# A change to a kernel

A Trainium2 kernel in raw Bass. Each change is traced through the code before it is run; then its result is given, and at the end why.

## The inputs

The reference program's inputs, by name, type and shape:

~~~text
L0_attn_x: float32 [2, 2048, 512]
L0_attn_norm_w: float32 [512]
L0_attn_norm_b: float32 [512]
L0_attn_x_proj_w: float32 [256, 512]
L0_attn_dt_proj_w: float32 [512, 128]
L0_attn_dt_proj_b: float32 [512]
L0_attn_A_log: float32 [512, 64]
L0_attn_D_param: float32 [512]
L0_attn_out_proj_w: float32 [512, 512]
L0_ffn_wa: float32 [512, 16]
L0_ffn_rg: float32 [16, 512, 256]
L0_ffn_rgb: float32 [16, 256]
L0_ffn_rw1: float32 [16, 512, 256]
L0_ffn_rb1: float32 [16, 256]
L0_ffn_rw2: float32 [16, 256, 512]
L0_ffn_rb2: float32 [16, 512]
L0_ffn_sg: float32 [2, 512, 256]
L0_ffn_sgb: float32 [2, 256]
L0_ffn_sw1: float32 [2, 512, 256]
L0_ffn_sb1: float32 [2, 256]
L0_ffn_sw2: float32 [2, 256, 512]
L0_ffn_sb2: float32 [2, 512]
~~~

## The kernel

This version passes the check below. Parts that the changes do not touch are left out, as marked.

~~~python
import itertools
from contextlib import ExitStack
import concourse.bass as bass
from concourse import mybir
F32 = mybir.dt.float32
U32 = mybir.dt.uint32
ALU = mybir.AluOpType
ACT = mybir.ActivationFunctionType
AX = mybir.AxisListType.X
P = 128
DIM = 512
G = DIM // P
T = 512
TS = T // P
BATCH, SEQ = 2, 2048
CPB = SEQ // T
CHUNKS = BATCH * CPB
TILES = CHUNKS * TS
NS = 64
RANK = 128
E, SH, F, TOPK = 16, 2, 256, 2
ITEMS = E + SH
FT = F // P
NPI = 4
ITERS = NS // NPI
BPC = 10
BLOCKS = BPC * CHUNKS
assert RANK == 2 * NS == P
assert BLOCKS >= TOPK * TILES + E - 1 and BPC + SH <= ITERS
NB = BPC // 2
EPS = 1e-5
UNITS = NS * G
HEAD = 4
AS = (3, 1, 2)
NA = len(AS)
# ... lines 36 to 90 stand in the diff
            self.order.append(turn)
            if kind == "gelu":
                q, place = divmod(latest[0] * 4 + latest[1] - 1 + gap, 4)
                assert q < NS
                self.act.setdefault((q, place + 1), []).append(turn)
                product = max(product, (q + 1, 0))
                continue
            at = free + gap
            for k in range(SIZE[kind]):
                self.pe.setdefault(at + k // dense, []).append((turn, k))
            last = self.end[turn] = at + (SIZE[kind] - 1) // dense
            free = last + 1
            q, j = divmod(last, 3)
            place = ((q, 2), (q, 3), (q + 1, 1))[j]
            if kind in BY_DVE:
                self.dve.setdefault((q, j + 2), []).append(turn)
# ... lines 107 to 115 stand in the diff
                self.sp.setdefault(q + 1, []).append(("wd", *turn))
                self.sp.setdefault(q + 2, []).append(("yo", *turn))
            if kind == "rgate" or kind in ("gate", "up") and turn[2] == FT - 1:
                self.sp.setdefault(q + 1, []).append(turn)
# ... lines 120 to 125 left out
            later = (2, "f"), (q + 1, "xT"), (9, "xn"), (self.end["s", TS - 1] // 3 + 2, "s")
        for at, what in later:
            self.sp.setdefault(at, []).append((what,))
# ... lines 129 to 149 stand in the diff
        if turn[0] == "gelu":
            begin, size = gated % RING, top - gated
            PIECES[c, turn] = [(a, b) for a, b in ((begin, min(begin + size, RING)), (0, begin + size - RING)) if a < b]
            count += len(PIECES[c, turn])
            for v in range(gated, top):
                GELUS[v] = count
# ... lines 156 to 162 stand in the diff
    def dram(name, shape, dt=F32):
        return nc.dram_tensor(name, shape, dt, kind="Internal").ap()
    xn_dram = dram("xn_scratch", [BATCH * SEQ, DIM])
    s_dram = dram("s_scratch", [BATCH * SEQ + T, DIM])
# ... lines 167 to 174 left out
    with ExitStack() as ctx:
        def sb(name, shape, dt=F32):
            return ctx.enter_context(nc.sbuf_tensor(name, shape, dt))
        def sem(name):
            return ctx.enter_context(nc.semaphore(name))
        xpw_sb = sb("xpw_sb", [P, G, RANK + 2 * NS])
        dtw_sb = sb("dtw_sb", [P, DIM])
# ... lines 182 to 189 left out
        eye_sb = sb("eye_sb", [P, P])
        tri_sb = sb("tri_sb", [P, P])
        ones_sb = sb("ones_sb", [P, P])
        iota_sb = sb("iota_sb", [P, P])
        gu = sb("gu", [P, RING, 2 * F])
# ... lines 195 to 197 left out
        swd = [sb(f"swd{e}", [P, FT, DIM]) for e in range(SH)]
        consts = (xpw_sb, xpw), (dtw_sb, dtw), (wa_sb, wa), (cols_sb, cols), (A, a_log), (eye_sb, eye), (iota_sb, iota)
        later_consts = ((ow_sb, ow), (eb_sb, eb), (eb2_sb, eb2), (tri_sb, tri), (mask_sb, mask), (tokid_sb, tokid),
# ... lines 201 to 209 stand in the diff
        zT = sb("zT", [P, G, T])
        stats = sb("stats", [P, TS, 6])
# ... lines 212 to 219 stand in the diff
        yacc = sb("yacc", [P, 2, DIM])
        ch = sb("ch", [P, NA, DIM])
        yT = gu_flat[:, G * T:2 * G * T].rearrange("p (g t) -> p g t", g=G)
# ... lines 223 to 226 left out
        hid = sb("hid", [P, SH, FT, T])
        aff = sb("aff", [P, TILES, E])
        top = sb("top", [P, TOPK, TILES])
# ... lines 230 to 239 left out
        part_f = sb("part_f", [P, 2, TOPK, TILES])
        be = sb("be", [P, 1])
        be_u = sb("be_u", [P, 1], U32)
# ... lines 243 to 250 stand in the diff
        h_b = (s_sb, wgu[:].rearrange("p a b c -> p (a b c)").rearrange("p (s d) -> p s d", s=TS))
        t_b = (zT, yT)
        x0_b = (x0T, hid[:].rearrange("p a b c -> p (a b) c"))
# ... lines 254 to 270 left out
        HT, COLS = TILES // 2, BLOCKS + 1
# ... lines 272 to 276 left out
        hT = [ctx.enter_context(nc.psum_tensor(f"hT{i}", [P, 512], F32)) for i in range(TS)]
        dA = [ctx.enter_context(nc.psum_tensor(f"dA{i}", [P, 512], F32)) for i in range(2)]
        FP = [ctx.enter_context(nc.psum_tensor(f"FP{i}", [P, 512], F32)) for i in range(2)]
        acc = {1: hT[2], 2: hT[3], 3: FP[1]}
        ffn = FP[0]
        s_bank = (hT[0], hT[1], dA[0], dA[1])
        pre_bank = [dA[0], dA[1], FP[0], FP[1]]
# ... lines 284 to 302 left out
        p1_act = sem("p1_act")
# ... lines 304 to 330 left out
        y_done = sem("y_done")
        state_done = sem("state_done")
        ycopy_done = sem("ycopy_done")
# ... lines 334 to 341 stand in the diff
        gelu_done = sem("gelu_done")
        shared_gelu = sem("shared_gelu")
        product_done = sem("product_done")
# ... lines 345 to 361 left out
        def _(sp):
# ... lines 363 to 368 left out
            for done in (*p1_out, *du_out, *xt_out, bt_out):
                sp.sem_inc(done, HEAD)
# ... lines 371 to 378 left out
            def store_b(c):
                sp.wait_ge(p1_act, c * 3 + 6)
                sp.dma_start(bt_dram[bass.ds(c * NS, NS), :], bcT[0:NS, :]).then_inc(bt_out, 16)
# ... lines 382 to 400 left out
            sp.dma_start(bt_dram[CHUNKS * NS:, :], bcT[0:NPI, :]).then_inc(bt_out, 16)
            store_du(CHUNKS - 1, 1)
            def expert(v):
                return sp.value_load(be_u[v:v + 1, 0:1], min_val=0, max_val=E - 1)
            def load_gate_up(v):
                i = expert(v)
# ... lines 407 to 419 stand in the diff
                sp.dma_start(spl[:, g, :], u_dram[c, :, g, :]).then_inc(u_in[g], 16)
            def load_d(c, g):
                sp.dma_start(sp_b[0][:, g, :], d_dram[c, :, g, :]).then_inc(d_in[g], 16)
# ... lines 423 to 426 left out
            sp.wait_ge(bt_out, CHUNKS * 16 + 16 + HEAD)
            sp.wait_ge(du_out[1], CHUNKS * 16 + HEAD)
            for j in range(NPI):
# ... lines 430 to 437 stand in the diff
                    v = block_of(what, c) + 1
                    if v < BLOCKS:
                        sp.wait_ge(bank_filled, ORD[c, what] + 1)
# ... lines 441 to 449 stand in the diff
                        v = block_of(turn, c)
                        sp.wait_ge(bank_freed, ORD[c, turn] + 1)
# ... lines 452 to 460 stand in the diff
                elif kind == "xT":
                    sp.wait_ge(bank_filled, ORD[c, ("y",) if c else ("list",)] + 1)
                    sp.dma_start(x0T[:], xt_dram[c]).then_inc(xT_in, 16)
                elif kind == "xn":
                    if c:
                        sp.wait_ge(f_out, c * 16)
                    else:
                        sp.wait_ge(bank_filled, ORD[c, ("list",)] + 1)
                    sp.dma_start(xn0[:], xn_v[c]).then_inc(n_in, 16)
                elif kind == "s" and c:
                    sp.wait_ge(bank_freed, ORD[c, ("s", TS - 1)] + 1)
                    sp.dma_start(s_v[c], s_sb[:]).then_inc(s_out, 16)
# ... lines 473 to 496 left out
            def load_s(c):
                sp.dma_start(s4[c % 3], s_v[c + 1]).then_inc(s4_in[c % 3], 16)
            sp.wait_ge(bank_filled, ORD[LAST, ("rgate", BPC - 1)] + 1)
            load_x(0)
            sp.wait_ge(f_out, LAST * 16)
            sp.wait_ge(s_out, LAST * 16)
# ... lines 503 to 505 left out
            for q in range(4):
                for what in final.sp.get(NS + q, ()):
                    task(LAST, what)
            sp.wait_ge(scan_done, CHUNKS * UNITS + HEAD)
            load_s(0)
# ... lines 511 to 520 stand in the diff
                    load_x(c + 1)
                sp.wait_ge(o4_done, c + 1)
                sp.dma_start(out_v[c], x4[c % 2]).then_inc(out_dma[c % 2], 16)
                if c + 3 < LAST:
                    load_f(c + 3)
                    load_s(c + 3)
            for s in range(TS):
                sp.wait_ge(o4_done, LAST + s + 1)
                sp.dma_start(out_v[LAST, :, s, :], x4[LAST % 2][:, s, :]).then_inc(out_dma[LAST % 2], 16)
            sp.wait_ge(out_dma[0], CHUNKS // 2 * 16)
            sp.wait_ge(out_dma[1], (CHUNKS // 2 - 1 + TS) * 16)
            sp.wait_ge(yo_out, BLOCKS * 16 + HEAD)
            for g in range(G):
                sp.wait_ge(u_in[g], CHUNKS * 16)
                sp.wait_ge(d_in[g], CHUNKS * 16)
            for j in range(NPI):
# ... lines 537 to 545 stand in the diff
            with pool.Fori(0, CHUNKS * 2) as r:
                wait_alone(pool, p1_stats, r + 1)
# ... lines 548 to 553 left out
            for i in range(2, 4):
                pool.wait_ge(later_in, 16 * len(later_consts))
                pool.wait_ge(col_done, i + 1)
                at = slice((i - 2) * HT, (i - 1) * HT)
                pool.tensor_tensor(cols_at[i], cols_at[i], tokid_sb[:, at].unsqueeze(2).to_broadcast([P, HT, COLS]),
                                   ALU.mult).then_inc(col_tok_pool, 1)
# ... lines 560 to 562 left out
            def expand(k, half):
                at = slice(half * 2, half * 2 + 2)
                pool.tensor_tensor(dbx[:, k % 2, at, :], spl[:, at, :],
                                   bbc[:, k, :].unsqueeze(1).to_broadcast([P, 2, T]), ALU.mult).then_inc(dbx_done, 1)
            for k in range(2):
                pool.wait_ge(b_in[k], 16)
                for half in range(2):
                    for g in range(half * 2, half * 2 + 2):
                        pool.wait_ge(u_in[g], 16)
# ... lines 572 to 581 stand in the diff
                    ahead = n + 2
                    if ahead < CHUNKS * NS:
                        pool.wait_ge(b_in[ahead % NPI], (ahead // NPI + 1) * 16)
                    for half in range(2):
                        if ahead < CHUNKS * NS:
# ... lines 587 to 589 left out
                            pool.wait_ge(scan_done, n * G + half * 2 + 2 + HEAD)
                            expand(ahead % NPI, half)
                        for turn in plans[c].pool.get((q, half), ()):
                            if turn[0] == "list":
                                pool.wait_ge(bank_freed, ORD[c, turn] + 1)
                                gather(0)
# ... lines 596 to 602 stand in the diff
                    pool.wait_ge(f4_done, (c - 2) * TOPK)
                for s in range(TS):
                    for j in range(TOPK):
                        tile = c * TS + s
# ... lines 607 to 612 stand in the diff
            pool.wait_ge(scan_done, CHUNKS * UNITS + HEAD)
            pool.wait_ge(state_done, CHUNKS * NS + HEAD)
# ... lines 615 to 622 left out
        def _(act):
            act.wait_ge(const_in, 16 * len(consts))
            act.activation(A[:], A[:], ACT.Exp).then_inc(a_exp, 1)
            for g in range(G):
                act.activation(dmat[:, g, :], eye_sb[:], ACT.Copy, scale=dpar[:, g:g + 1]).then_inc(dmat_done, 1)
            for done, n in ((p1_act, 3), (yo_out, HEAD), (relu_done, G),
                            (state_done, HEAD), (ch_done, NA)):
                act.sem_inc(done, n)
            def transposed(c, p, used=None):
                act.wait_ge(xt_out[p], (c - p) * 8 + HEAD)
                for g in range(G):
                    act.wait_ge(p1_tr, c * (2 * G) + (g + 1 + 2 * G))
                    act.activation(x0_b[p][:, g, :], x_bank[g][:], ACT.Copy).then_inc(p1_cp, 1)
                if used is not None:
                    act.wait_ge(u_done, used)
                for g in range(G):
                    act.wait_ge(p1_tr, c * (2 * G) + (G + g + 1 + 2 * G))
                    act.activation(t_b[p][:, g, :], pre_bank[g][:], ACT.Identity, scale=nw[:, g:g + 1],
                                   bias=nb[:, g:g + 1]).then_inc(p1_cp, 1)
            def projected(c, p):
                act.wait_ge(p1_pe, c * 4 + 1)
# ... lines 644 to 653 stand in the diff
                    act.activation(spl_b[p][:, g, :], pre_bank[g][:], ACT.Abs, bias=dtb[:, g:g + 1])\
                        .then_inc(abs_done, 1)
                    act.activation(sp_b[p][:, g, :], pre_bank[g][:], ACT.Relu, bias=dtb[:, g:g + 1])\
                        .then_inc(relu_done, 1)
            def softplus(c, p):
# ... lines 659 to 661 left out
                act.activation(spl_b[p][:], spl_b[p][:], ACT.Ln, bias=1.0).then_inc(ln_done, 1)
# ... lines 663 to 683 left out
            def keep(c, turn):
                kind, at = turn[0], turn[1:]
                act.wait_ge(bank_filled, ORD[c, turn] + 1)
                if kind == "y":
                    act.activation(zT[:, :, 0:P], ffn[:].rearrange("p (g t) -> p g t", g=G), ACT.Copy)\
                        .then_inc(bank_freed, 1)
                elif kind == "w":
                    act.activation(WT[:], ffn[0:ITEMS, :], ACT.Copy).then_inc(bank_freed, 1)
# ... lines 692 to 704 stand in the diff
                    act.activation(s_sb[:, at[0], :], ffn[:], ACT.Copy).then_inc(bank_freed, 1)
                elif kind == "gate":
                    e, f = at
# ... lines 708 to 718 stand in the diff
                if j == 0 and c:
                    act.wait_ge(bank_filled, ORD[c, ("s", TS - 1)] + 1)
# ... lines 721 to 724 left out
            def step(n):
# ... lines 726 to 735 left out
                def times_c(s):
                    act.wait_ge(hT_done, (n - 1) * TS + (1, 2, 3, 4)[(3, 0, 1, 2).index(s)] + HEAD)
                    act.wait_ge(aT_done, (n - 1) * NA + AS.index(s) + 1)
# ... lines 739 to 758 left out
                act.activation(state[:, :, q:q + 1], h[:, (n - 1) % 2, :, T - 1:T], ACT.Copy).then_inc(state_done, 1)
# ... lines 760 to 771 left out
            for turn in final.act.get((NS, 1), ()):
                keep(CHUNKS - 1, turn)
            def keep_s(s):
                if s == 0:
                    act.wait_ge(s_out, (CHUNKS - 1) * 16)
# ... lines 777 to 784 stand in the diff
            for s in range(TS):
                act.wait_ge(f4_done, LAST * TOPK + 2 + s)
                act.activation(xn0[:, s, :], xn0[:, s, :], ACT.Silu).then_inc(silu_done, 1)
        @block.vector
        def _(dve):
# ... lines 790 to 794 left out
            for done, n in ((scan_done, HEAD), (y_done, HEAD), (cc_done, 1)):
                dve.sem_inc(done, n)
            dve.wait_ge(a_exp, 1)
            dve.tensor_scalar(A[:], A[:], -1.0, None, ALU.mult).then_inc(dve_const, 1)
            dve.wait_ge(dve_const, 4)
            def norms(c, p, first=False):
                wait_alone(dve, x_in[p], (c - p) * 8 + 16)
                for r, (src, dst) in enumerate(((x_b[p], n_b[p]), (n_b[p], h_b[p]))):
                    for s in range(TS):
                        last = dve.bn_stats(stats[:, s, :], src[:, s, :])
                    last.then_inc(p1_bn, 1)
                    wait_alone(dve, p1_bn, c * 2 + r + 1)
                    for s in range(TS):
                        last = dve.bn_aggr(mv[:, s, :], stats[:, s, :])
                    last.then_inc(p1_stats, 1)
# ... lines 810 to 813 left out
                    for s in range(TS):
                        last = dve.tensor_scalar(dst[:, s, :], src[:, s, :], mv[:, s, 0:1], rstd[:, s:s + 1],
                                                 ALU.subtract, ALU.mult)
                    last.then_inc(p1_norm, 1)
                    if r == 0:
                        wait_alone(dve, p1_norm, c * 2 + 1)
            def keep_c(c):
                dve.wait_ge(p1_pe, c * 4 + 4)
                dve.tensor_copy(cc[:, bass.ds(c * TS, TS), :],
                                hT[3][:].rearrange("p (s n) -> p s n", s=TS)[:, :, NS:2 * NS]).then_inc(cc_done, 1)
            def deltas(c, p):
# ... lines 825 to 828 left out
                dve.tensor_tensor(spl_b[p][:], sp_b[p][:], t_b[p][:], ALU.mult).then_inc(u_done, 1)
# ... lines 830 to 838 left out
            def choose(c):
                at = slice(c * TS, (c + 1) * TS)
                dve.wait_ge(p1_act, c * 3 + 4)
# ... lines 842 to 909 left out
            for what, done, wide, dst in ((1, col_done, COLS, cols_at), (0, row_done, P, row_at)):
                for j in range(TOPK):
                    for half in range(2):
                        at = slice(half * HT, (half + 1) * HT)
# ... lines 914 to 916 left out
            def take(c, turn):
                kind, at = turn[0], turn[1:]
# ... lines 919 to 931 left out
            def step(n):
# ... lines 933 to 944 left out
                def y_add():
                    dve.wait_ge(hT_done, (n - 1) * TS + 2 + HEAD)
                    y, weight = yacc[:, c % 2, :], cc[:, c * TS, q:q + 1]
                    if q == 0:
                        dve.tensor_scalar(y, hT[1][:], weight, None, ALU.mult).then_inc(y_done, 1)
                    else:
                        dve.wait_ge(y_done, n - 1 + HEAD)
                        dve.scalar_tensor_tensor(y, hT[1][:], weight, y, ALU.mult, ALU.add).then_inc(y_done, 1)
# ... lines 953 to 969 left out
            def weigh(c):
# ... lines 971 to 973 left out
                else:
                    dve.wait_ge(bank_freed, ORD[LAST, ("sdown", TS - 1)] + 1)
# ... lines 976 to 985 left out
            def finish(c):
                dve.wait_ge(silu_done, c + 1)
                dve.wait_ge(s4_in[c % 3], c // 3 * 16 + 16)
                dve.tensor_tensor(s4[c % 3], s4[c % 3], f4[c % 3], ALU.mult).then_inc(g4_done, 1)
# ... lines 990 to 997 left out
            for s in range(TS):
                dve.wait_ge(silu_done, LAST + s + 1)
                dve.tensor_tensor(s_sb[:, s, :], s_sb[:, s, :], xn0[:, s, :], ALU.mult).then_inc(g4_done, 1)
            dve.wait_ge(x4_in[LAST % 2], CHUNKS // 2 * 16)
            for s in range(TS):
                dve.wait_ge(g4_done, LAST + s + 1)
                dve.tensor_tensor(x4[LAST % 2][:, s, :], x4[LAST % 2][:, s, :], s_sb[:, s, :], ALU.add).then_inc(o4_done, 1)
        @block.tensor
        def _(pe):
            pe.wait_ge(const_in, 16 * len(consts))
            pe.wait_ge(dve_const, 3)
            for done, n in ((p1_tr, 2 * G), (hT_done, HEAD), (aT_done, NA)):
                pe.sem_inc(done, n)
            def transposes(c, p):
                for r, (src, banks) in enumerate(((n_b[p], x_bank), (h_b[p], pre_bank))):
                    pe.wait_ge(p1_norm, c * 2 + r + 1)
                    if r == 0:
                        pe.wait_ge(p1_act, c * 3 + 3)
# ... lines 1016 to 1018 left out
                    for g in range(G):
                        for s in range(TS):
                            last = pe.transpose(banks[g][:, s * P:(s + 1) * P], src[:, s, g * P:(g + 1) * P], eye_sb[:])
                        last.then_inc(p1_tr, 1)
            def projections(c, p):
                xnT = t_b[p]
                pe.wait_ge(p1_cp, c * (2 * G) + G)
                for s in range(TS):
                    for k in range(G):
                        last = pe.matmul(hT[3][:, s * E:(s + 1) * E], x0_b[p][:, k, s * P:(s + 1) * P], wa_sb[:, k, :],
                                         start=(k == 0), stop=(k == G - 1))
                last.then_inc(p1_pe, 1)
                pe.wait_ge(p1_cp, c * (2 * G) + 2 * G)
                for bank, at in ((hT[0], 0), (hT[1], RANK)):
                    for k in range(G):
                        last = pe.matmul(bank[:], xpw_sb[:, k, at:at + P], xnT[:, k, :], start=(k == 0),
                                         stop=(k == G - 1))
# ... lines 1036 to 1042 stand in the diff
                    last = pe.transpose(hT[3][:, s * P:(s + 1) * P], bcT[:, s * P:(s + 1) * P], eye_sb[:])
                last.then_inc(p1_pe, 1)
            transposes(0, 0)
# ... lines 1046 to 1055 left out
            pe.wait_ge(p1_act, CHUNKS * 3 + 3)
# ... lines 1057 to 1061 left out
            def skip(bank, s, last):
# ... lines 1063 to 1066 left out
            def part(c, turn, k):
                kind, at = turn[0], turn[1:]
                last = k == SIZE[kind] - 1
                if k == 0 and ORD[c, turn]:
                    pe.wait_ge(bank_freed, ORD[c, turn])
# ... lines 1072 to 1086 left out
                elif kind == "w":
                    pe.wait_ge(w_done, 1)
                    for s in range(TS):
                        op = pe.transpose(ffn[0:ITEMS, s * P:(s + 1) * P], W[:, c * TS + s, :], eye_sb[:])
                elif kind == "tok":
                    pe.wait_ge(xg_in, block_of(turn, c) * 16 + 16)
# ... lines 1093 to 1113 stand in the diff
                        pe.wait_ge(bank_freed, ORD[c, ("y",)] + 1)
                    op = pe.matmul(ffn[:], zT[:, k, at[0] * P:(at[0] + 1) * P], ow_sb[:, k, :], start=(k == 0), stop=last)
                elif kind in ("gate", "up"):
# ... lines 1117 to 1124 stand in the diff
                        op = pe.matmul(ffn[:], WT[:, rows], eb2_sb[:], start=True, stop=False)
                    else:
                        e, f = divmod(k - 1, FT)
                        op = pe.matmul(ffn[:], hid[:, e, f, rows], swd[e][:, f, :], start=False, stop=last)
                if last:
                    op.then_inc(bank_filled, 1)
            def window(n):
# ... lines 1132 to 1140 left out
                def turn_h(to, s):
                    for g in range(G):
                        last = pe.transpose(to[:, g * P:(g + 1) * P], hb[:, g, s * P:(s + 1) * P], eye_sb[:])
                    last.then_inc(hT_done, 1)
                def gather_y(s, at):
                    for g in range(G):
                        last = pe.matmul(acc[s][:, g * P:(g + 1) * P], ch[:, s - 1, g * P:(g + 1) * P], eye_sb[:],
                                         start=(at % NS == 0 and g == 0), stop=(at % NS == NS - 1 and g == G - 1),
                                         is_transpose=True)
                    last.then_inc(aT_done, 1)
                def fresh(s, at):
                    if at % NS == 0 and at:
                        pe.wait_ge(ycopy_done, (at // NS - 1) * NA + AS.index(s) + 1)
# ... lines 1154 to 1158 left out
                for g in range(G):
                    pe.wait_ge(scan_done, n * G + g + 1 + HEAD)
                    last = pe.transpose(hT[0][:, g * P:(g + 1) * P], hb[:, g, 3 * P:4 * P], eye_sb[:])
                last.then_inc(hT_done, 1)
# ... lines 1163 to 1181 left out
            def s_part(s):
                pe.wait_ge(ycopy_done, CHUNKS * NA)
                pe.wait_ge(bank_freed, ORD[CHUNKS, ("y",)] + 1)
                for k in range(G):
                    last = pe.matmul(s_bank[s][:], zT[:, k, s * P:(s + 1) * P], ow_sb[:, k, :], start=(k == 0),
                                     stop=(k == G - 1))
                last.then_inc(s_tail, 1)
# ... lines 1189 to 1194 stand in the diff
    from concourse.bass_utils import run_bass_kernel_spmd
    v = {k.removeprefix("L0_"): np.asarray(a) for k, a in inputs.items()}
    def tiles(a):
        return a.reshape(-1, P, *a.shape[1:]).swapaxes(0, 1)
    def both(r, s):
        return np.concatenate([v["ffn_" + r], v["ffn_" + s]], 0)
# ... lines 1201 to 1206 left out
    arrays = {
# ... lines 1208 to 1211 left out
        "ow": tiles(v["attn_out_proj_w"].T),
        "cols": np.stack([v["attn_norm_w"], v["attn_norm_b"], v["attn_dt_proj_b"], v["attn_D_param"]])
        .reshape(4, G, P).transpose(2, 0, 1),
# ... lines 1215 to 1221 stand in the diff
        "iota": np.tile(np.arange(P, dtype=np.float32), (P, 1)),
        "mask": mask,
        "tokid": np.arange(BATCH * SEQ, dtype=np.float32).reshape(TILES, P).T,
# ... lines 1225 to 1227 left out
    args = [nc.dram_tensor(k, a.shape, mybir.dt.from_np(a.dtype), kind="ExternalInput").ap() for k, a in arrays.items()]
    args.append(nc.dram_tensor("out", [BATCH * SEQ, DIM], F32, kind="ExternalOutput").ap())
# ... lines 1230 to 1232 left out
~~~

## The check

Each version is built for the chip and then run in the instruction-level simulator with its race detector on. The run must end, and the outputs must be finite and agree with the reference within bounds. A version can fail by a data race, a semaphore race, a deadlock, NaN or inf, wrong values, a read of memory that it has not written, or a refusal by the build. The simulator fills memory that was never written with NaN and refuses most reads of bytes that still belong to an earlier tile.

## Change 1, to the kernel above

~~~diff
--- before.py
+++ after.py
@@ -36,55 +36,48 @@
 LAST = CHUNKS - 1
 RING = BPC + 1
 BY_DVE = ("up", "sdown", "list")
-SIZE = {"y": 1, "w": 1, "hid": 1, "rdown": FT, "tok": 1, "rgate": 1 + G, "s": G, "gate": G, "up": G, "sdown": 1 + SH * FT,
+SIZE = {"y": 1, "w": 1, "rdown": FT, "tok": 1, "rgate": G, "s": G, "gate": G, "up": G, "sdown": 1 + SH * FT,
         "skip": 1, "gelu": 0, "list": TOPK * TILES}
 FIRST = [
     (0, 4, "list"), (1, 1, "w"),
-    (6, 1, "tok", 0), (2, 1, "rgate", 0), (1, 1, "tok", 1), (2, 1, "rgate", 1), (2, 1, "tok", 2), (1, 1, "rgate", 2),
-    (2, 1, "tok", 3), (2, 1, "rgate", 3), (1, 1, "gate", 0, 0), (2, 1, "gate", 0, 1), (2, 1, "tok", 4),
-    (1, 2, "rgate", 4), (0, 1, "skip", 1), (2, 1, "gate", 1, 0), (2, 1, "gate", 1, 1), (1, 1, "tok", 5),
-    (5, 1, "gelu", 0), (2, 1, "up", 0, 0), (2, 1, "rgate", 5), (1, 1, "tok", 6), (2, 1, "up", 0, 1),
-    (2, 1, "up", 1, 0), (1, 4, "up", 1, 1), (2, 1, "rgate", 6), (2, 1, "sdown", 0), (1, 1, "tok", 7),
-    (2, 1, "rgate", 7), (2, 1, "sdown", 1), (0, 1, "skip", 2), (1, 1, "tok", 8), (2, 1, "rgate", 8),
-    (2, 1, "tok", 9), (1, 1, "rgate", 9), (0, 1, "skip", 3), (2, 1, "sdown", 2), (1, 1, "sdown", 3),
+    (6, 1, "tok", 0), (2, 1, "rgate", 0), (2, 1, "tok", 1), (2, 1, "rgate", 1), (2, 1, "tok", 2), (2, 1, "rgate", 2),
+    (2, 1, "gate", 0, 0), (2, 1, "tok", 3), (2, 1, "rgate", 3), (2, 1, "gate", 0, 1), (2, 1, "gate", 1, 0),
+    (2, 1, "tok", 4), (2, 1, "rgate", 4), (2, 1, "gate", 1, 1), (0, 1, "gelu", 0), (0, 1, "skip", 1),
+    (2, 1, "tok", 5), (2, 1, "up", 0, 0), (2, 1, "rgate", 5), (2, 1, "up", 0, 1), (2, 1, "tok", 6),
+    (2, 1, "rgate", 6), (2, 1, "up", 1, 0), (2, 1, "up", 1, 1), (2, 1, "tok", 7), (2, 1, "rgate", 7),
+    (0, 1, "skip", 2), (2, 1, "sdown", 0), (2, 1, "tok", 8), (2, 1, "rgate", 8), (0, 1, "skip", 3),
+    (2, 1, "sdown", 1), (2, 1, "sdown", 2), (2, 1, "tok", 9), (2, 1, "rgate", 9), (1, 1, "sdown", 3),
 ]
 USUAL = [
-    (0, 1, "tok", 0), (0, 1, "rgate", 0), (0, 1, "hid", 0), (1, 1, "rdown", 0), (1, 1, "y"), (0, 1, "tok", 1),
-    (0, 1, "rgate", 1), (0, 1, "hid", 1), (1, 1, "rdown", 1), (1, 1, "w"), (0, 1, "s", 0), (2, 1, "hid", 2),
-    (0, 1, "rdown", 2), (0, 1, "tok", 2), (2, 1, "s", 1), (1, 1, "s", 2), (0, 1, "s", 3), (1, 1, "rgate", 2),
-    (1, 1, "hid", 3), (0, 1, "tok", 3), (1, 1, "rgate", 3), (1, 1, "gate", 0, 0), (0, 1, "gate", 0, 1),
-    (2, 1, "tok", 4), (1, 2, "rgate", 4), (0, 1, "skip", 1), (0, 1, "gate", 1, 0), (0, 1, "rdown", 3),
-    (0, 1, "hid", 4), (0, 1, "rdown", 4), (0, 1, "gate", 1, 1), (1, 1, "tok", 5), (5, 1, "gelu", 0),
-    (2, 1, "up", 0, 0), (0, 1, "hid", 5), (1, 1, "rgate", 5), (0, 1, "tok", 6), (0, 1, "up", 0, 1),
-    (0, 1, "up", 1, 0), (1, 4, "up", 1, 1), (1, 1, "rdown", 5), (0, 1, "hid", 6), (1, 1, "rdown", 6),
-    (0, 1, "rgate", 6), (0, 1, "sdown", 0), (0, 1, "hid", 7), (3, 1, "tok", 7), (1, 1, "rgate", 7),
-    (0, 1, "sdown", 1), (0, 2, "rdown", 7), (0, 1, "skip", 2), (0, 1, "hid", 8), (0, 1, "tok", 8),
-    (1, 1, "rgate", 8), (0, 1, "rdown", 8), (2, 1, "hid", 9), (0, 1, "tok", 9), (1, 1, "rgate", 9),
-    (1, 1, "rdown", 9), (1, 1, "skip", 3), (1, 1, "sdown", 2), (0, 1, "sdown", 3),
+    (0, 1, "w"), (3, 1, "y"), (2, 1, "rdown", 0), (1, 1, "tok", 0), (0, 1, "rgate", 0), (1, 1, "s", 0),
+    (1, 1, "rdown", 1), (1, 1, "tok", 1), (0, 1, "rgate", 1), (2, 1, "s", 1), (1, 1, "s", 2), (1, 1, "rdown", 2),
+    (1, 1, "tok", 2), (0, 1, "rgate", 2), (1, 1, "s", 3), (2, 1, "gate", 0, 0), (1, 1, "rdown", 3), (1, 1, "tok", 3),
+    (0, 1, "rgate", 3), (1, 1, "gate", 0, 1), (1, 1, "gate", 1, 0), (2, 1, "rdown", 4), (1, 1, "tok", 4),
+    (0, 1, "rgate", 4), (1, 1, "gate", 1, 1), (0, 1, "gelu", 0), (0, 1, "skip", 1), (1, 1, "tok", 5),
+    (1, 1, "up", 0, 0), (2, 1, "rdown", 5), (0, 1, "rgate", 5), (1, 1, "up", 0, 1), (1, 1, "rdown", 6),
+    (1, 1, "tok", 6), (0, 1, "rgate", 6), (1, 1, "up", 1, 0), (2, 1, "up", 1, 1), (1, 1, "rdown", 7),
+    (1, 1, "tok", 7), (0, 1, "rgate", 7), (0, 1, "skip", 2), (1, 1, "sdown", 0), (1, 1, "rdown", 8),
+    (2, 1, "tok", 8), (0, 1, "rgate", 8), (0, 1, "skip", 3), (1, 1, "sdown", 1), (1, 1, "sdown", 2),
+    (1, 1, "rdown", 9), (1, 1, "tok", 9), (0, 1, "rgate", 9), (1, 1, "sdown", 3),
 ]
 FINAL = [
-    (0, 1, "y"), (2, 1, "w"), (0, 1, "hid", 0), (0, 1, "tok", 0), (0, 1, "s", 0), (0, 1, "rgate", 0), (0, 1, "s", 1),
-    (0, 1, "rdown", 0), (0, 1, "hid", 1), (0, 2, "rdown", 1), (0, 1, "tok", 1), (0, 1, "gate", 0, 0),
-    (0, 1, "hid", 2), (0, 1, "rdown", 2), (0, 1, "rgate", 1), (0, 1, "tok", 2), (0, 1, "rgate", 2), (0, 1, "hid", 3),
-    (0, 1, "rdown", 3), (0, 1, "gate", 0, 1), (0, 1, "gate", 1, 0), (0, 1, "tok", 3), (0, 1, "gate", 1, 1),
-    (0, 1, "rgate", 3), (0, 1, "tok", 4), (0, 1, "rgate", 4), (0, 1, "hid", 4), (0, 1, "rdown", 4),
-    (1, 1, "gelu", 0), (0, 1, "tok", 5), (0, 3, "s", 2), (0, 1, "hid", 5), (1, 1, "rgate", 5), (0, 1, "rdown", 5),
-    (0, 1, "hid", 6), (0, 1, "rdown", 6), (0, 1, "tok", 6), (0, 1, "rgate", 6), (0, 3, "up", 0, 0), (1, 1, "tok", 7),
-    (0, 1, "rgate", 7), (0, 1, "hid", 7), (0, 1, "rdown", 7), (0, 1, "tok", 8), (0, 2, "s", 3), (0, 1, "hid", 8),
-    (0, 1, "rgate", 8), (0, 1, "tok", 9), (0, 1, "rdown", 8), (0, 1, "up", 0, 1), (0, 1, "rgate", 9),
-    (0, 1, "hid", 9), (0, 1, "rdown", 9), (0, 2, "up", 1, 0), (1, 3, "up", 1, 1), (0, 1, "skip", 1),
-    (4, 1, "gelu", 1), (0, 2, "sdown", 0), (2, 1, "hid", 10), (0, 1, "rdown", 10), (0, 1, "hid", 11),
-    (0, 2, "rdown", 11), (0, 1, "sdown", 1), (0, 1, "hid", 12), (0, 1, "rdown", 12), (1, 1, "hid", 13),
-    (0, 1, "rdown", 13), (0, 1, "hid", 14), (0, 1, "rdown", 14), (0, 1, "sdown", 2), (0, 1, "hid", 15),
-    (0, 1, "rdown", 15), (0, 1, "hid", 16), (0, 1, "sdown", 3), (0, 1, "skip", 2), (0, 1, "rdown", 16),
-    (0, 1, "hid", 17), (1, 2, "rdown", 17), (0, 1, "hid", 18), (1, 2, "rdown", 18), (0, 1, "hid", 19),
-    (0, 1, "skip", 3), (1, 1, "rdown", 19),
+    (0, 1, "w"), (3, 1, "y"), (1, 1, "rdown", 0), (1, 1, "tok", 0), (0, 1, "rgate", 0), (1, 1, "s", 0),
+    (1, 1, "rdown", 1), (1, 1, "tok", 1), (0, 1, "rgate", 1), (0, 1, "s", 1), (1, 1, "gate", 0, 0),
+    (1, 1, "rdown", 2), (1, 1, "tok", 2), (0, 1, "rgate", 2), (1, 1, "gate", 0, 1), (0, 1, "gate", 1, 0),
+    (1, 1, "rdown", 3), (1, 1, "tok", 3), (0, 1, "rgate", 3), (1, 1, "s", 2), (1, 1, "rdown", 4), (0, 1, "tok", 4),
+    (0, 1, "rgate", 4), (1, 1, "gate", 1, 1), (0, 1, "gelu", 0), (1, 1, "s", 3), (1, 1, "tok", 5),
+    (1, 1, "up", 0, 0), (0, 1, "rdown", 5), (0, 1, "rgate", 5), (1, 1, "up", 0, 1), (1, 1, "rdown", 6),
+    (1, 1, "tok", 6), (0, 1, "rgate", 6), (1, 1, "up", 1, 0), (0, 1, "rdown", 7), (1, 1, "tok", 7),
+    (0, 1, "rgate", 7), (0, 1, "skip", 1), (1, 1, "up", 1, 1), (1, 1, "rdown", 8), (1, 1, "tok", 8),
+    (0, 1, "rgate", 8), (0, 1, "skip", 2), (0, 1, "rdown", 9), (1, 1, "tok", 9), (0, 1, "rgate", 9),
+    (1, 1, "sdown", 0), (1, 1, "rdown", 10), (0, 1, "skip", 3), (1, 1, "sdown", 1), (0, 1, "rdown", 11),
+    (1, 1, "sdown", 2), (1, 1, "rdown", 12), (1, 1, "rdown", 13), (1, 1, "sdown", 3), (0, 1, "rdown", 14),
 ]
 class Plan:
     def __init__(self, table):
         self.order, self.end = [], {}
         self.pe, self.act, self.dve, self.pool, self.sp = {}, {}, {}, {}, {}
-        free, latest, product = 0, (0, 1), (0, 0)
+        free, latest, product, freed = 0, (0, 1), (0, 0), {}
         for gap, dense, *turn in table:
             turn = tuple(turn)
             kind = turn[0]
@@ -107,9 +100,10 @@
             elif kind != "skip":
                 self.act.setdefault(place, []).append(turn)
                 latest = max(latest, place)
-            if kind == "hid":
-                self.pool.setdefault(max(product, (1, 0)), []).append(turn)
-                product = (q + 1, 0)
+            if kind == "rdown":
+                place = max(product, (at // 3 - 3, 0), (freed.get(turn[1] - 2, -1) + 1, 0))
+                self.pool.setdefault(place, []).append(turn)
+                freed[turn[1]] = q
             if kind in ("tok", "list"):
                 self.pool.setdefault((q + 1, 1), []).append(turn)
             if kind == "rdown":
@@ -129,21 +123,21 @@
 usual, final = Plan(USUAL), Plan(FINAL)
 plans = [Plan(FIRST)] + [usual] * (CHUNKS - 2) + [final]
 def block_of(turn, c):
-    return (c - (turn[0] in ("hid", "rdown"))) * BPC + turn[1]
+    return (c - (turn[0] == "rdown")) * BPC + turn[1]
 def turns(c):
     if c == CHUNKS:
-        return [("y",)]
+        return [("y",)] + [("rdown", i) for i in range(NB, BPC)]
     return [t for t in plans[c].order if t[0] not in ("skip", "gelu") and (
-        c or not (t[0] in ("y", "s") or t[0] in ("hid", "rdown") and block_of(t, c) < 0))]
+        c or not (t[0] in ("y", "s") or t[0] == "rdown" and block_of(t, c) < 0))]
 ORD = {}
 for c in range(CHUNKS + 1):
     for turn in turns(c):
         ORD[c, turn] = len(ORD)
 GELUS, GELU_OF, PIECES = {}, {}, {}
 gated, count = 0, 0
-for c in range(CHUNKS):
-    top, shared = gated, False
-    for turn in plans[c].order:
+for c in range(CHUNKS + 1):
+    top, shared = (gated if c < CHUNKS else BLOCKS), False
+    for turn in plans[c].order if c < CHUNKS else [("gelu", 0)]:
         if turn[0] == "rgate":
             top = block_of(turn, c) + 1
         shared = shared or turn == ("gate", SH - 1, FT - 1)
@@ -156,7 +150,7 @@
             gated = top
             if shared and c not in GELU_OF:
                 GELU_OF[c] = turn
-HIDDEN = {block_of(t, c): rank for (c, t), rank in ORD.items() if t[0] == "hid"}
+DOWN = {block_of(t, c): rank for (c, t), rank in ORD.items() if t[0] == "rdown"}
 def build(nc, x, xpw, dtw, wa, ow, cols, a_log, ew, eb, ebr, eb2, eye, tri, iota, mask, tokid, out):
     x_v = x.rearrange("(c s p) d -> c p s d", s=TS, p=P)
     out_v = out.rearrange("(c s p) d -> c p s d", s=TS, p=P)
@@ -201,9 +195,10 @@
                         *((swd[e], ew[E + e, :, 2 * G * F:].rearrange("p (k d) -> p k d", k=FT)) for e in range(SH)))
         nhalf = sb("nhalf", [P, TS])
         wgu = sb("wgu", [P, 2, G, F])
-        wd = sb("wd", [P, FT, DIM])
-        sw = sb("sw", [P, G, F])
-        brow = sb("brow", [1, 2 * F])
+        wd = sb("wd", [P, FT, DIM]), xpw_sb[:].rearrange("p g r -> p (g r)").rearrange("p (k d) -> p k d", k=FT)
+        drbc = sb("drbc", [P, 2, T])
+        sw = sb("sw", [P, G, F]), drbc[:].rearrange("p a t -> p (a t)").rearrange("p (k f) -> p k f", k=G)
+        bcol = sb("bcol", [P, 2, 2 * FT])
         xn0 = sb("xn0", [P, TS, DIM])
         s_sb = sb("s_sb", [P, TS, DIM])
         x0T = sb("x0T", [P, G, T])
@@ -212,8 +207,7 @@
         mv = sb("mv", [P, TS, 2])
         veps = sb("veps", [P, TS])
         rstd = sb("rstd", [P, TS])
-        drT = sb("drT", [P, T])
-        bcT = sb("bcT", [2 * NS, T])
+        drT, bcT = drbc[:, 0, :], drbc[:, 1, :]
         cc = sb("cc", [P, TILES, NS])
         sp = sb("sp", [P, G, T])
         spl = sb("spl", [P, G, T])
@@ -243,8 +237,7 @@
         tok_sb = sb("tok_sb", [P, BLOCKS + 1], U32)
         xg = sb("xg", [P, DIM])
         xgT = sb("xgT", [P, G, P])
-        hidr = sb("hidr", [P, F])
-        hidrT = sb("hidrT", [P, FT, P])
+        hidr = sb("hidr", [P, 2, FT, P])
         yo = sb("yo", [P, DIM])
         x_b = (h[:, 0], h[:, 1])
         n_b = (xn0, dbx[:, 1])
@@ -334,8 +327,9 @@
         dmat_done = sem("dmat_done")
         xT_in = sem("xT_in")
         f_out, s_out = sem("f_out"), sem("s_out")
-        gate_in, up_in, wd_in, sw_in = sem("gate_in"), sem("up_in"), sem("wd_in"), sem("sw_in")
+        gate_in, up_in, wd_in, sw_in = sem("gate_in"), sem("up_in"), [sem(f"wd_in{i}") for i in range(2)], [sem(f"sw_in{i}") for i in range(SH)]
         xg_in = sem("xg_in")
+        bias_in = [sem(f"bias_in{i}") for i in range(2)]
         yo_out = sem("yo_out")
         bank_filled = sem("bank_filled")
         bank_freed = sem("bank_freed")
@@ -407,13 +401,13 @@
                 for half, done in enumerate((gate_in, up_in)):
                     sp.dma_start(wgu[:, half], ew[bass.ds(i, 1), :, half * G * F:(half + 1) * G * F]
                                  .rearrange("o p (k f) -> (o p) k f", k=G)).then_inc(done, 16)
-                sp.dma_start(brow[:], ebr[bass.ds(i, 1), :]).then_inc(up_in, 16)
+                sp.dma_start(bcol[:, v % 2, :], ebr[bass.ds(i, 1), :, :].rearrange("o p f -> (o p) f")).then_inc(bias_in[v % 2], 16)
             def load_wd(v):
-                sp.dma_start(wd[:], ew[bass.ds(expert(v), 1), :, 2 * G * F:].rearrange("o p (k d) -> (o p) k d", k=FT))\
-                    .then_inc(wd_in, 16)
+                sp.dma_start(wd[v % 2][:], ew[bass.ds(expert(v), 1), :, 2 * G * F:].rearrange("o p (k d) -> (o p) k d", k=FT))\
+                    .then_inc(wd_in[v % 2], 16)
             def load_shared(e, half):
-                sp.dma_start(sw[:], ew[E + e, :, half * G * F:(half + 1) * G * F].rearrange("p (k f) -> p k f", k=G))\
-                    .then_inc(sw_in, 16)
+                sp.dma_start(sw[e][:], ew[E + e, :, half * G * F:(half + 1) * G * F].rearrange("p (k f) -> p k f", k=G))\
+                    .then_inc(sw_in[e], 16)
             def load_b(row, j):
                 sp.dma_start(bbc[:, j, :], bt_dram[row, :].partition_broadcast(P)).then_inc(b_in[j], 16)
             def load_u(c, g):
@@ -430,8 +424,10 @@
                 load_b(j, j)
             sp.wait_ge(be_done, 1)
             load_gate_up(0)
-            load_wd(0)
-            load_shared(0, 0)
+            for i in range(2):
+                load_wd(i)
+            for i in range(SH):
+                load_shared(i, 0)
             def task(c, what):
                 kind = what[0]
                 if kind == "rgate":
@@ -441,9 +437,9 @@
                         load_gate_up(v)
                 elif kind == "wd":
                     turn = what[1:]
-                    if (c, turn) in ORD and block_of(turn, c) + 1 < BLOCKS:
+                    if (c, turn) in ORD and block_of(turn, c) + 2 < BLOCKS:
                         sp.wait_ge(bank_filled, ORD[c, turn] + 1)
-                        load_wd(block_of(turn, c) + 1)
+                        load_wd(block_of(turn, c) + 2)
                 elif kind == "yo":
                     turn = what[1:]
                     if (c, turn) in ORD:
@@ -452,9 +448,9 @@
                         sp.dma_start(y_dram[v * P:(v + 1) * P, :], yo[:]).then_inc(yo_out, 16)
                 elif kind in ("gate", "up"):
                     e = what[1]
-                    if (c, kind, e) != (CHUNKS - 1, "up", SH - 1):
+                    if (c, kind) != (CHUNKS - 1, "up"):
                         sp.wait_ge(bank_filled, ORD[c, what] + 1)
-                        load_shared((e + 1) % SH, (kind == "up") ^ (e == SH - 1))
+                        load_shared(e, kind == "gate")
                 elif kind == "f" and c:
                     sp.wait_ge(bank_freed, ORD[c - 1, ("sdown", TS - 1)] + 1)
                     sp.dma_start(f_v[c], xn0[:]).then_inc(f_out, 16)
@@ -511,10 +507,13 @@
             load_s(1)
             sp.wait_ge(bank_filled, ORD[LAST, ("sdown", TS - 1)] + 1)
             load_x(1)
+            sp.wait_ge(bank_filled, ORD[CHUNKS, ("y",)] + 1)
+            load_s(2)
+            for i in range(NB, BPC):
+                task(CHUNKS, ("wd", "rdown", i))
+                task(CHUNKS, ("yo", "rdown", i))
             sp.wait_ge(product_done, BLOCKS)
             load_f(2)
-            sp.wait_ge(bank_filled, ORD[CHUNKS, ("y",)] + 1)
-            load_s(2)
             for c in range(LAST):
                 if c:
                     sp.wait_ge(out_dma[(c - 1) % 2], (c + 1) // 2 * 16)
@@ -537,9 +536,12 @@
                 sp.wait_ge(b_in[j], CHUNKS * ITERS * 16)
             sp.wait_ge(xg_in, BLOCKS * 16)
             sp.wait_ge(gate_in, BLOCKS * 16)
-            sp.wait_ge(up_in, BLOCKS * 32)
-            sp.wait_ge(wd_in, BLOCKS * 16)
-            sp.wait_ge(sw_in, CHUNKS * 2 * SH * 16)
+            sp.wait_ge(up_in, BLOCKS * 16)
+            for i in range(2):
+                sp.wait_ge(bias_in[i], BLOCKS // 2 * 16)
+            for i in range(2):
+                sp.wait_ge(wd_in[i], BLOCKS // 2 * 16)
+                sp.wait_ge(sw_in[i], CHUNKS * 2 * 16)
         @block.gpsimd
         def _(pool):
             pool.wait_ge(dve_const, 1)
@@ -572,10 +574,10 @@
                     expand(k, half)
             def product(v):
                 pool.wait_ge(gelu_done, GELUS[v])
-                if v:
-                    pool.wait_ge(bank_filled, HIDDEN[v - 1] + 1)
-                pool.tensor_tensor(hidr[:], gu[:, v % RING, 0:F], gu[:, v % RING, F:2 * F], ALU.mult)\
-                    .then_inc(product_done, 1)
+                if v > 1:
+                    pool.wait_ge(bank_filled, DOWN[v - 2] + 1)
+                pool.tensor_tensor(hidr[:, v % 2].rearrange("p f t -> p (f t)"), gu[:, v % RING, 0:F],
+                                   gu[:, v % RING, F:2 * F], ALU.mult).then_inc(product_done, 1)
             for c in range(CHUNKS):
                 for q in range(NS):
                     n = c * NS + q
@@ -596,7 +598,7 @@
                             elif turn[0] == "tok" and block_of(turn, c) + 1 < BLOCKS:
                                 pool.wait_ge(bank_filled, ORD[c, turn] + 1)
                                 gather(block_of(turn, c) + 1)
-                            elif turn[0] == "hid" and (c, turn) in ORD:
+                            elif turn[0] == "rdown" and (c, turn) in ORD:
                                 product(block_of(turn, c))
             def rows_of(c):
                 if c >= 3:
@@ -607,6 +609,8 @@
                         pool.indirect_dma_start(r4[c % 3][j][:, s, :], None, y_dram,
                                                 bass.IndirectOffsetOnAxis(slot_u[:, j, tile:tile + 1], 0))\
                             .then_inc(rows4[c % 3], 16)
+            for i in range(NB, BPC):
+                product(block_of(("rdown", i), CHUNKS))
             pool.wait_ge(yo_out, BLOCKS * 16 + HEAD)
             pool.wait_ge(exp_done, CHUNKS * UNITS)
             rows_of(0)
@@ -644,10 +648,10 @@
                 act.activation(aff[:, bass.ds(c * TS, TS), :], hT[3][:, 0:TS * E].rearrange("p (s e) -> p s e", s=TS),
                                ACT.Exp, scale=-1.0).then_inc(p1_act, 1)
                 act.wait_ge(p1_pe, c * 4 + 2)
-                act.activation(drT[:], hT[0][:], ACT.Copy).then_inc(p1_act, 1)
+                act.activation(drT, hT[0][:], ACT.Copy).then_inc(p1_act, 1)
                 act.wait_ge(p1_pe, c * 4 + 3)
                 act.wait_ge(bt_out, c * 16 + HEAD)
-                act.activation(bcT[:], hT[1][:], ACT.Copy).then_inc(p1_act, 1)
+                act.activation(bcT, hT[1][:], ACT.Copy).then_inc(p1_act, 1)
                 act.wait_ge(du_out[p], (c - p) * 16 + HEAD)
                 for g in range(G):
                     act.wait_ge(pre_done, c * G + g + 1)
@@ -692,13 +696,17 @@
                 elif kind == "tok":
                     act.activation(xgT[:], ffn[:].rearrange("p (k t) -> p k t", k=G), ACT.Copy).then_inc(bank_freed, 1)
                 elif kind == "rgate":
-                    act.activation(gu[:, block_of(turn, c) % RING, :], ffn[:], ACT.Copy).then_inc(bank_freed, 1)
+                    v = block_of(turn, c)
+                    act.wait_ge(bias_in[v % 2], v // 2 * 16 + 16)
+                    if v >= RING:
+                        act.wait_ge(product_done, v - RING + 1)
+                    for f in range(2 * FT):
+                        op = act.activation(gu[:, v % RING, f * P:(f + 1) * P], ffn[:, f * P:(f + 1) * P], ACT.Identity,
+                                            bias=bcol[:, v % 2, f:f + 1])
+                    op.then_inc(bank_freed, 1)
                 elif kind == "rdown":
                     act.wait_ge(yo_out, block_of(turn, c) * 16 + HEAD)
                     act.activation(yo[:], ffn[:], ACT.Copy).then_inc(bank_freed, 1)
-                elif kind == "hid":
-                    act.activation(hidrT[:], ffn[:, 0:F].rearrange("p (f t) -> p f t", f=FT), ACT.Copy)\
-                        .then_inc(bank_freed, 1)
                 elif kind == "s":
                     if at[0] == 0 and c > 1:
                         act.wait_ge(s_out, (c - 1) * 16)
@@ -708,11 +716,14 @@
                     act.activation(hid[:, e, f, :], ffn[:], ACT.Identity, bias=eb_sb[:, 0, e, f:f + 1])\
                         .then_inc(bank_freed, 1)
             def gelu(c, turn):
-                done = [t for t in plans[c].order[:plans[c].order.index(turn)] if t[0] in ("rgate", "gate")][-1]
-                act.wait_ge(bank_freed, ORD[c, done] + 1)
+                if c < CHUNKS:
+                    done = [t for t in plans[c].order[:plans[c].order.index(turn)] if t[0] in ("rgate", "gate")][-1]
+                    act.wait_ge(bank_freed, ORD[c, done] + 1)
+                else:
+                    act.wait_ge(bank_freed, ORD[LAST, ("rgate", BPC - 1)] + 1)
                 for a, b in PIECES[c, turn]:
                     act.activation(gu[:, a:b, 0:F], gu[:, a:b, 0:F], ACT.Gelu).then_inc(gelu_done, 1)
-                if GELU_OF[c] == turn:
+                if c < CHUNKS and GELU_OF[c] == turn:
                     act.activation(hid[:].rearrange("p a b c -> p (a b c)"), hid[:].rearrange("p a b c -> p (a b c)"),
                                    ACT.Gelu).then_inc(shared_gelu, 1)
             def keep_y(c, j):
@@ -777,8 +788,11 @@
                 act.wait_ge(s_tail, s + 1)
                 act.activation(s_sb[:, s, :], s_bank[s][:], ACT.Copy).then_inc(s_kept, 1)
             keep(CHUNKS, ("y",))
+            gelu(CHUNKS, ("gelu", 0))
             for s in range(TS):
                 keep_s(s)
+            for i in range(NB, BPC):
+                keep(CHUNKS, ("rdown", i))
             for c in range(LAST):
                 act.wait_ge(f4_done, c * TOPK + TOPK)
                 act.activation(f4[c % 3], f4[c % 3], ACT.Silu).then_inc(silu_done, 1)
@@ -1036,7 +1050,7 @@
                     last.then_inc(p1_pe, 1)
                 pe.wait_ge(p1_act, c * 3 + 5)
                 for g in range(G):
-                    pe.matmul(pre_bank[g][:], dtw_sb[:, g * P:(g + 1) * P], drT[:], start=True, stop=True)\
+                    pe.matmul(pre_bank[g][:], dtw_sb[:, g * P:(g + 1) * P], drT, start=True, stop=True)\
                         .then_inc(pre_done, 1)
                 pe.wait_ge(p1_act, c * 3 + 6)
                 for s in range(TS):
@@ -1093,21 +1107,18 @@
                     for g in range(G):
                         op = pe.transpose(ffn[:, g * P:(g + 1) * P], xg[:, g * P:(g + 1) * P], eye_sb[:])
                 elif kind == "rgate":
+                    half, f = divmod(k, FT)
+                    if f == 0:
+                        pe.wait_ge(up_in if half else gate_in, block_of(turn, c) * 16 + 16)
+                    for g in range(G):
+                        op = pe.matmul(ffn[:, k * P:(k + 1) * P], wgu[:, half, g, f * P:(f + 1) * P], xgT[:, g, :],
+                                       start=(g == 0), stop=(g == G - 1))
+                elif kind == "rdown":
+                    v = block_of(turn, c)
                     if k == 0:
-                        pe.wait_ge(gate_in, block_of(turn, c) * 16 + 16)
-                        pe.wait_ge(up_in, block_of(turn, c) * 32 + 32)
-                        op = pe.matmul(ffn[:], ones_sb[0:1, :], brow[0:1, :], start=True, stop=False)
-                    else:
-                        op = pe.matmul(ffn[:].rearrange("p (a f) -> p a f", a=2), xgT[:, k - 1, :], wgu[:, :, k - 1, :],
-                                       start=False, stop=last)
-                elif kind == "hid":
-                    pe.wait_ge(product_done, block_of(turn, c) + 1)
-                    for f in range(FT):
-                        op = pe.transpose(ffn[:, f * P:(f + 1) * P], hidr[:, f * P:(f + 1) * P], eye_sb[:])
-                elif kind == "rdown":
-                    if k == 0:
-                        pe.wait_ge(wd_in, block_of(turn, c) * 16 + 16)
-                    op = pe.matmul(ffn[:], hidrT[:, k, :], wd[:, k, :], start=(k == 0), stop=last)
+                        pe.wait_ge(product_done, v + 1)
+                        pe.wait_ge(wd_in[v % 2], v // 2 * 16 + 16)
+                    op = pe.matmul(ffn[:], hidr[:, v % 2, k, :], wd[v % 2][:, k, :], start=(k == 0), stop=last)
                 elif kind == "s":
                     if k == 0:
                         pe.wait_ge(ycopy_done, c * NA)
@@ -1117,8 +1128,8 @@
                     e, f = at
                     if k == 0 and f == 0:
                         pe.wait_ge(xT_in, c * 16 + 16)
-                        pe.wait_ge(sw_in, (c * 2 * SH + (kind == "up") * SH + e + 1) * 16)
-                    op = pe.matmul(ffn[:], sw[:, k, f * P:(f + 1) * P], x0T[:, k, :], start=(k == 0), stop=last)
+                        pe.wait_ge(sw_in[e], (c * 2 + (kind == "up") + 1) * 16)
+                    op = pe.matmul(ffn[:], sw[e][:, k, f * P:(f + 1) * P], x0T[:, k, :], start=(k == 0), stop=last)
                 else:
                     rows = slice(at[0] * P, (at[0] + 1) * P)
                     if k == 0:
@@ -1189,6 +1200,9 @@
             part(CHUNKS, ("y",), 0)
             for s in range(TS):
                 s_part(s)
+            for i in range(NB, BPC):
+                for k in range(FT):
+                    part(CHUNKS, ("rdown", i), k)
 def kernel(**inputs):
     import numpy as np
     import concourse.bacc as bacc
@@ -1215,7 +1229,7 @@
         "a_log": tiles(v["attn_A_log"]),
         "ew": np.concatenate([gate_up, down], 2),
         "eb": np.stack([v["ffn_sgb"], v["ffn_sb1"]]).reshape(2, SH, FT, P).transpose(3, 0, 1, 2),
-        "ebr": np.concatenate([both("rgb", "sgb"), both("rb1", "sb1")], 1),
+        "ebr": np.concatenate([both("rgb", "sgb"), both("rb1", "sb1")], 1).reshape(ITEMS, 2 * FT, P).swapaxes(1, 2),
         "eb2": both("rb2", "sb2"),
         "eye": np.eye(P, dtype=np.float32),
         "tri": np.triu(np.ones((P, P), np.float32), 1),
~~~

### Trace

1. Inventory, in diff order.
- Tables: "hid" is gone, SIZE["rgate"] = G, and the pool place comes from "rdown".
- `turns(CHUNKS)` and GELUS gain a tail. HIDDEN becomes DOWN.
- Buffers: `wd` is a pair (second over `xpw_sb`), `sw` a pair (second over new `drbc`), `drT`/`bcT` lie in `drbc`, `bcol` replaces `brow`, and `hidr` is `[P,2,FT,P]`.
- Semaphores: `wd_in[2]`, `sw_in[2]`, `bias_in[2]`. `up_in` counts 16 per block.
- SP: loads, tasks, tail order, final counts.
- Pool: `product`, with a tail after the chunk loop.
- ACT: `rgate` adds bias; tail gelu and tail keeps.
- PE: `rgate` is transposed, `rdown` reads `hidr`, and there is a tail.
- Host: `ebr` is reshaped.

2. Values. `rgate` part k gives `half, f = divmod(k, FT)`, k = 0..3, and writes `ffn[:, k*P:(k+1)*P]` = W columns by tokens, four matmuls with start at g=0. Does a later start harm an earlier column block? The Trainium skill's PSUM page says start clears bits over the bank, not data. Each earlier block is already complete, so nothing is lost. `ebr` becomes [18,128,4]: columns 0,1 hold the gate bias, 2,3 the up bias, and `bcol[:, v%2, f:f+1]` for f=0..3 matches. `hidr[:, v%2, k, :]` is [feature, token], the stationary operand for [token, d]. The `hid` transpose is thus not needed.

3. Shapes and space. `xpw_sb` has 4*256 = 1024 floats per partition and `wd` needs 2*512 = 1024. `drbc` has 1024 and `sw` needs 4*256 = 1024. 2*NS = 128, so `bcT` keeps its partitions. `brow` gave up 2 KiB, `drT`+`bcT` trade 4 KiB for `drbc`, `hidrT`'s 1 KiB goes to `hidr`, `bcol` adds 32 B: space falls. The bias operand is fp32 [P,1] in SBUF, legal for ACT. The pool operands are all in SBUF.

4. Is phase 1 finished with `drbc` and `xpw_sb` when SP runs `load_wd(1)` and `load_shared(1, 0)`? SP has waited for `bt_out` at CHUNKS*16+16+HEAD, which covers its own reads of `bcT`. `du_out[1]` at CHUNKS*16 follows the relu of chunk 7, which waits `pre_done`, so the `drT` matmuls are complete; the `xpw_sb` matmuls precede the ACT copies behind them. The PE transposes of `bcT` feed `keep_c`, which waits `p1_pe` at c*4+4 on DVE. `be_done` should come later on that queue, but its lines are left out.

5. Table lengths against 3*64 = 192 slots. FIRST: 16 slots of list, 106 others, gaps 68, total 190; last slot 189, window 63. USUAL: sizes 143, gaps 46, total 189. FINAL: sizes 153, gaps 36, total 189. `rdown 14` ends at 188, window 62; its `yo` task is at 64, run by `final.sp.get(NS + q)`. Its product place is max(187//3-3, 59+1) = 60, inside the pool loop.

6. Blocks. FINAL rdown 0..14 is blocks 60..74 and the tail's 5..9 is 75..79. Gelu in chunk 0 covers 0..4, chunk 1 covers 5..14 as slots (5,11),(0,4), chunk 7 covers 65..74, the tail 75..79 as (9,11),(0,3). Is any product placed before its gelu? USUAL rdown 0..4 use the previous chunk's gelu; rdown 5 follows this one, and starts ten slots after gate 1,1 ends, past the gelu's window + 1. FINAL rdown 10..14 need at most block 74, covered.

7. Ring of 11. `rgate` v overwrites slot v%11 and ACT waits `product_done` at v-RING+1, so block v-11 was read. v=10: no wait, slot 10 fresh. v=11: waits 1, the product for rdown 0 of chunk 1, earlier in USUAL. v=79: waits 69, block 68, rdown 8 of FINAL, also earlier. No cycle.

8. `hidr` slot v%2: `product` waits for `DOWN[v-2]+1`, so PE is done with v-2. Could pool stall on a rdown in a window that needs pool? Its place is at least one window after the rdown v-2 end, and two later windows' `dbx` have been expanded or are being expanded. Among the closest: rdown 13 at slot 179 (window 59), product at 56+1 = 57. That leaves PE free to advance.

9. `wd`: 0 and 1 are loaded first, v+2 after rdown v is filled. Tail tasks: `rdown 13` and `14` of LAST load 75 and 76; tail 5,6,7 load 77,78,79. Each semaphore totals 40*16 = BLOCKS//2*16. `bcol`: v+1 is loaded once rgate v is filled. PE began rgate v only after `bank_freed` passed rgate v-1, the last reader of that slot. Each `bias_in` has one DMA in flight.

10. `sw`: gate e reloads half 1, up e reloads half 0, each after its last matmul is filled. Waits are (c*2+1)*16 and (c*2+2)*16. Total is 1+8*2-1 = 16 loads, equal to CHUNKS*2.

11. `yo`: ACT in window 60 (rdown 13) waits for the store tasked at SP step 61. Does that lock? The old FINAL had rdown 10 and 11 ending two slots apart with the same `yo` delay, so the distance is no smaller. SP's per-window waits are left out.

12. Tail. PE: y, `s_part`, rdown 5..9. ACT: keep y, gelu, `keep_s`, keeps: same order. Pool: products 75..79, then `yo_out`. SP: y filled, `load_s(2)`, then wd/yo tasks, then `product_done` and `load_f(2)`. `yo` of block 74 was issued before these, so keep of 75 can go. No cycle.

13. `load_s(2)` no longer stands behind `product_done`. If `s4[2]` lay over `gu`, the tail gelu and products would race with it. The lines placing `s4` are left out; its own guard is the y bank and `load_f(2)` keeps the product guard, which hints that only `f4[2]` needs it. Nothing printed shows a clash.

14. Order of uses: `tok i+1` always follows `rgate i`, so `xgT` is safe. s follows y in both tables. `skip` internals are left out.

15. Weighing. No printed line gives a fault. The riskiest new access is the tail use of `gu` and `hidr` beside the early `load_s(2)`; for `gu` reuse in the loop, `act.wait_ge(product_done, v - RING + 1)` closes it. Second is `sw[1]` over `drbc`, closed by the `bt_out` and `du_out` waits. The forecast is a pass; a data race is the main alternative.

Verdict before the run: it passes the check (chance of passing: 80 in 100).

### Result

The version passed the check.

## Why change 1 passed

A near version failed with a semaphore race:

~~~text
SemaphoreRace: SP (I-371) increments semaphore 170:bias_in from 32 to 48 and is not ordered after Activation (I-9038)'s wait for it >= 32, which can be met by SP (I-340) (incremented it to 32) and also by this update: on hardware the wait may pass after either.
~~~

From that version to this one (the hunks that bear on the fault; one other is left out):

~~~diff
--- before.py
+++ after.py
@@ -328,7 +328,7 @@
         xT_in = sem("xT_in")
         f_out, s_out = sem("f_out"), sem("s_out")
-        gate_in, up_in, wd_in, sw_in = sem("gate_in"), sem("up_in"), sem("wd_in"), sem("sw_in")
-        bias_in = sem("bias_in")
+        gate_in, up_in, wd_in, sw_in = sem("gate_in"), sem("up_in"), [sem(f"wd_in{i}") for i in range(2)], [sem(f"sw_in{i}") for i in range(SH)]
         xg_in = sem("xg_in")
+        bias_in = [sem(f"bias_in{i}") for i in range(2)]
         yo_out = sem("yo_out")
         bank_filled = sem("bank_filled")
@@ -402,11 +402,11 @@
                     sp.dma_start(wgu[:, half], ew[bass.ds(i, 1), :, half * G * F:(half + 1) * G * F]
                                  .rearrange("o p (k f) -> (o p) k f", k=G)).then_inc(done, 16)
-                sp.dma_start(bcol[:, v % 2, :], ebr[bass.ds(i, 1), :, :].rearrange("o p f -> (o p) f")).then_inc(bias_in, 16)
+                sp.dma_start(bcol[:, v % 2, :], ebr[bass.ds(i, 1), :, :].rearrange("o p f -> (o p) f")).then_inc(bias_in[v % 2], 16)
             def load_wd(v):
                 sp.dma_start(wd[v % 2][:], ew[bass.ds(expert(v), 1), :, 2 * G * F:].rearrange("o p (k d) -> (o p) k d", k=FT))\
-                    .then_inc(wd_in, 16)
+                    .then_inc(wd_in[v % 2], 16)
             def load_shared(e, half):
                 sp.dma_start(sw[e][:], ew[E + e, :, half * G * F:(half + 1) * G * F].rearrange("p (k f) -> p k f", k=G))\
-                    .then_inc(sw_in, 16)
+                    .then_inc(sw_in[e], 16)
             def load_b(row, j):
                 sp.dma_start(bbc[:, j, :], bt_dram[row, :].partition_broadcast(P)).then_inc(b_in[j], 16)
@@ -696,5 +698,5 @@
                 elif kind == "rgate":
                     v = block_of(turn, c)
-                    act.wait_ge(bias_in, v * 16 + 16)
+                    act.wait_ge(bias_in[v % 2], v // 2 * 16 + 16)
                     if v >= RING:
                         act.wait_ge(product_done, v - RING + 1)
@@ -1116,5 +1118,5 @@
                     if k == 0:
                         pe.wait_ge(product_done, v + 1)
-                        pe.wait_ge(wd_in, v * 16 + 16)
+                        pe.wait_ge(wd_in[v % 2], v // 2 * 16 + 16)
                     op = pe.matmul(ffn[:], hidr[:, v % 2, k, :], wd[v % 2][:, k, :], start=(k == 0), stop=last)
                 elif kind == "s":
@@ -1127,5 +1129,5 @@
                     if k == 0 and f == 0:
                         pe.wait_ge(xT_in, c * 16 + 16)
-                        pe.wait_ge(sw_in, (c * 2 * SH + (kind == "up") * SH + e + 1) * 16)
+                        pe.wait_ge(sw_in[e], (c * 2 + (kind == "up") + 1) * 16)
                     op = pe.matmul(ffn[:], sw[e][:, k, f * P:(f + 1) * P], x0T[:, k, :], start=(k == 0), stop=last)
                 else:
~~~

The easiest place to break is the bias load. `load_gate_up(v + 1)` is issued once `rgate` v is in its bank. ACT only then reads `bcol[:, v % 2, ...]`, so ACT's wait for block v's bias has no order against the next load's increment. Nor, in the pair that the message names, is that increment ordered after block v's own bias load: PE's `rgate` waits for `gate_in` and `up_in`, not for the bias.

In the near version both used one `bias_in`. The message shows it: I-371 raises it from 32 to 48, unordered with Activation's wait for `>= 32`. By the printed formula that wait is block 1's (`v * 16 + 16`), and each block's bias load adds 16 once, in block order, so the rise from 32 to 48 is block 2's load.

Here the load does `then_inc(bias_in[v % 2], 16)` and ACT waits `bias_in[v % 2]` for `v // 2 * 16 + 16`. Block 2 raises `bias_in[0]`; block 1 waits on `bias_in[1]`. The last wait on `bias_in[0]`, block 0's, is ordered first: PE begins `rgate` 1 only after `pe.wait_ge(bank_freed, ORD[c, turn])`, and block 0's keep is under that count.

`wd_in` and `sw_in` had the same form: `load_wd(0)` and `load_wd(1)` fly together, as do the two shared loads. Their failure alone is not run.

The deciding rule is the message's, for an increment that is also not ordered after the increments the wait counted. The Trainium skill's DMA page agrees: two DMAs in flight on one semaphore can satisfy a wait early, so each in-flight slot needs its own.

On a chip. No chip run of this version is shown, and a pass in the simulator leaves that open.

The trace in hindsight. The forecast was right. Step 9 decided it: it ties the load of v+1 to `rgate` v being filled, and that to `bank_freed` passing `rgate` v-1, so each `bias_in` has one DMA in flight. Step 10 gives the `sw_in[e]` counts, 16 loads each. It does not say why one shared semaphore would race, and the weighing ranks other accesses as riskier.

The slot sums recount to 190, 189 and 189.

Step 4 (`be_done`), step 11 (SP's per-window waits), step 13 (where `s4` lies) and step 14 (`skip`) rested on left-out lines. The result settles steps 11 and 13 for the simulator: no hang over `yo`, and no race from the earlier `load_s(2)`.

To carry over. When a DMA-loaded buffer is doubled so that the next load can be issued before the consumer of the current one has waited and before the current load is known to have landed, check that each slot has its own semaphore, and that the wait on a slot's semaphore, or the increments it counts, are ordered before that slot's next load.
